# A change to a kernel

A Trainium2 kernel in raw Bass. Each change is traced through the code before it is run; then its result is given, and at the end why.

## The inputs

From the reference program:

~~~python
kernel_name = 'mk_vit_tower_d1_tok_img1024_r4_b172aa'
~~~

The reference program's inputs, by name, type and shape:

~~~text
x: float32 [8, 256, 256, 1]
L0_tok_Wa: float32 [1024, 1]
L0_tok_ba: float32 [1]
L0_tok_Wd1: float32 [3072, 3]
L0_tok_bd1: float32 [3]
L0_tok_Wd2: float32 [12288, 3]
L0_tok_bd2: float32 [3]
L0_tok_Wd3: float32 [49152, 3]
L0_tok_bd3: float32 [3]
L0_attn_A: float32 [64]
L0_attn_Wb: float32 [256, 64]
L0_attn_bb: float32 [64]
L0_attn_Wc: float32 [64, 256]
L0_attn_bc: float32 [256]
L0_attn_Wd: float32 [256, 256]
L0_attn_bd: float32 [256]
L0_attn_Wdelta: float32 [256, 64]
L0_attn_bdelta: float32 [64]
L0_ffn_clip_x: float32 [1]
L0_ffn_clip_down: float32 [1]
L0_ffn_w_gate: float32 [704, 256]
L0_ffn_w_up: float32 [704, 256]
L0_ffn_w_down: float32 [256, 704]
~~~

## The kernel

This version passes the check below. Parts that the changes do not touch are left out, as marked.

~~~python
from contextlib import ExitStack
import concourse.bass as bass
from concourse import mybir
def build_tower(nc, x, dot_weights, mixer_weights, channel_params, row_params, gate_rows, up_rows, down_rows, out):
    fp32, bf16, i16 = mybir.dt.float32, mybir.dt.bfloat16, mybir.dt.int16
    ALU, ACT, AX = mybir.AluOpType, mybir.ActivationFunctionType, mybir.AxisListType
    P = 128
    IMAGES, T, C, _ = x.shape
    HALVES = 2
    B = IMAGES // HALVES
    S = P // B
    R = T // S
    CH = C // P
    HID = P // 2
    INTER = down_rows.shape[2] - HID
    NT = INTER // P
    REST = INTER - NT * P
    TILES = NT + 1
    BLK = 512
    NBLK = HALVES * P * R // BLK
    TPB = BLK // P
    PAIR = B // 2 * T
    QMAX = 127.0
    EPS = 1e-5
    NW = 10
    A_, V_, H_, D_ = range(4)
    REF_ORDER = (H_, V_, D_)
    with ExitStack() as ctx:
        def sb(name, shape, dt=fp32):
            return ctx.enter_context(nc.sbuf_tensor(name, shape, dt))
        def sem(name):
            return ctx.enter_context(nc.semaphore(name))
        class Arena:
            def __init__(self, name, floats):
                self.tensor, self.floats, self.at = sb(name, [P, floats]), floats, 0
            def take(self, shape, dt=fp32, size=4):
                n = 1
                for k in shape[1:]:
                    n *= k
                words = n * size // 4
                v = self.tensor[0:shape[0], self.at:self.at + words]
                self.at += words
                assert self.at <= self.floats
                if dt != fp32:
                    v = v.bitcast(dt)
                names = "abcde"[:len(shape) - 1]
                sizes = dict(zip(names, shape[1:]))
                return v.rearrange(f"p ({' '.join(names)}) -> p {' '.join(names)}", **sizes) if len(names) > 1 else v
            def clear(self):
                self.at = 0
        early = Arena("early", R * C // 4 + R * C // 16 + 2 * HALVES * R * C + 2 * (R * C + R * C // 4 + R * C // 16))
        raw = Arena("raw", 3 * TILES * C * 3 // 2)
# ... lines 53 to 61 left out
        ones = sb("ones", [P, P])
        level_scale = sb("level_scale", [P, 4])
        eps = sb("eps", [P, 1])
        FIRST_LOADS = tuple(slice(r, r + R // 4) for r in range(0, R, R // 4))
# ... lines 66 to 117 left out
        hT = state_mem.take([P, HALVES, PAIR])
        wabs = sb("wabs", [P, 3, TILES])
        wscale = sb("wscale", [P, 3, TILES])
        winv = sb("winv", [P, 3, TILES])
        wg_i = raw.take([P, TILES, C], i16, 2)
        wu_i = raw.take([P, TILES, C], i16, 2)
        wdn_i = raw.take([P, CH, TILES * P], i16, 2)
        wg_q = wg_f[:, 0:TILES // 2, :].rearrange("p t c -> p (t c)").bitcast(bf16).rearrange("p (t c) -> p t c", t=TILES)
        wu_q = wu_f[:, 0:TILES // 2, :].rearrange("p t c -> p (t c)").bitcast(bf16).rearrange("p (t c) -> p t c", t=TILES)
        wdn_q = wdn_f[:, 0:CH // 2, :].rearrange("p a i -> p (a i)").bitcast(bf16).rearrange("p (a i) -> p a i", a=CH)
        wqT = sb("wqT", [P, 36, P], bf16)
        diag = sb("diag", [P, CH, P])
        dn_row = sb("dn_row", [P, C])
        out_row = sb("out_row", [P, C])
        sig = sb("sig", [P, 3, 2])
# ... lines 133 to 136 left out
        xinv = sb("xinv", [P, 1])
        gscale = sb("gscale", [P, 2, TILES])
        state_mem.clear()
        xq_i = state_mem.take([P, HALVES, R, C], i16, 2)
        xq = state_mem.take([P, HALVES, R, C], bf16, 2)
        xqT = state_mem.take([P, NBLK, CH, BLK], bf16, 2)
        NU = NBLK * NT + NBLK // 2
        SIL, UPS = 5, 2
        silu = state_mem.take([P, SIL, BLK])
        early.clear()
        act = early.take([P, NU, BLK])
        amax = sb("amax", [P, NU // 2])
        atop = sb("atop", [P, 1])
        amax1 = sb("amax1", [P, 1])
        ascale = sb("ascale", [P, 1])
        ainv = sb("ainv", [P, 1])
        raw.clear()
        act_i = raw.take([P, NU, BLK], i16, 2)
        up_s = raw.take([P, UPS, BLK])
        middle.clear()
        act_q = middle.take([P, NU, BLK], bf16, 2)
        WARM_NORM, WARM_PROJECT, WARM_FFN, WARM_DOWN, WARM_SCALE = 10, 4, 14, 16, 3
        NPAIR = HALVES * R // 2
        state_mem.clear()
        scaled = state_mem.take([P, 4, 2 * C])
        early.clear()
        res = early.take([P, NPAIR, 2 * C])
        bank = [ctx.enter_context(nc.psum_tensor(f"bank{n}", [P, 512], fp32)) for n in range(8)]
        OWN = [4, 0]
        def own(half, k):
            return bank[OWN[half] + k]
        def xq_bank(k, c):
            n = 6 + c if k == 0 else 6 + (k + 1) % 2
            at = 0 if k == 0 else c * BLK
            return bank[n][:, :].bitcast(bf16)[:, at:at + BLK]
        def down_bank(n, i):
            return bank[0 if (n, i) == (NPAIR - 1, 1) else n]
        x_in = [sem(f"x_in{n}") for n in range(len(FIRST_LOADS) + 1)]
        wT_in = sem("wT_in")
        mixer_in, col_in, rows_sem = sem("mixer_in"), sem("col_in"), sem("rows_sem")
        gate_in, up_in, down_in = sem("gate_in"), sem("up_in"), sem("down_in")
        consts, pool_seq = sem("consts"), sem("pool_seq")
# ... lines 179 to 195 left out
        winv_ready, wi_ready, wq_ready = sem("winv_ready"), sem("wi_ready"), sem("wq_ready")
        wqT_psum, wqT_ready = sem("wqT_psum"), sem("wqT_ready")
        diag_ready, dn_psum = sem("diag_ready"), sem("dn_psum")
# ... lines 199 to 203 left out
        xq_ready, xqT_psum, xqT_ready = sem("xq_ready"), sem("xqT_psum"), sem("xqT_ready")
        gate_done, up_done, silu_ready, act_ready = sem("gate_done"), sem("up_done"), sem("silu_ready"), sem("act_ready")
        amax_ready, ainv_ready = sem("amax_ready"), sem("ainv_ready")
        xqT_dve_ready, up_out, pool_act_ready = sem("xqT_dve_ready"), sem("up_out"), sem("pool_act_ready")
# ... lines 208 to 211 left out
            def __init__(self, engine, semaphore):
                self.engine, self.semaphore, self.n = engine, semaphore, 0
            def mark(self, instruction):
                self.n += 1
                instruction.then_inc(self.semaphore, 1)
                return self.n
            def wait(self, n):
                self.engine.wait_ge(self.semaphore, n)
            def link(self, instruction):
                self.wait(self.mark(instruction))
# ... lines 222 to 231 left out
        UNITS_BY_BLOCK = [sum(1 for _, k0, k1 in units if max(k0, k1 or 0) <= k) for k in range(NBLK)]
        QUANT_ORDER, BLOCK_DONE = [], {}
        for k in range(NBLK):
            if k % 2 == 0:
                QUANT_ORDER.append(unit_of[NT, k])
            QUANT_ORDER += [unit_of[t, k] for t in range(NT)]
            BLOCK_DONE[k] = len(QUANT_ORDER)
        ROUND_ON_DVE = QUANT_ORDER[0:6:2] + QUANT_ORDER[7::3]
        GROUPS = ((0, 1), (1, 0))
        GROUP_ORDER = ((0, 1, 2, 3), (1, 0, 2, 3))
        LAST_ACT_ROWS = 5
        ACT_ROWS = (R, R // 2)
        POOL_PAIRS = (0, 1, 2, 3)
        BLOCKS_BY_UNIT = 2
        POOL_UNITS = range(1, NU - 2, 2)
        def pool_units(n):
            return sum(1 for u in range(n) if u in POOL_UNITS)
        def dve_units(n):
            return n - pool_units(n)
        block = ctx.enter_context(nc.Block())
        @block.sync
# ... lines 253 to 278 left out
        def _(pool):
# ... lines 280 to 304 left out
            def add_bias(half):
                pool.wait_ge(hT_ready, half + 1)
                for n in range(R // 2):
                    rows = h[:, half, 2 * n:2 * n + 2, :]
                    nc.gpsimd.tensor_tensor(rows, rows, bias.unsqueeze(1).to_broadcast([P, 2, C]),
                                            ALU.add).then_inc(biased, 1)
# ... lines 311 to 319 left out
            for m, u in enumerate(POOL_UNITS):
                pool.wait_ge(silu_ready, u + 1)
                pool.wait_ge(up_out, m + 1)
                nc.gpsimd.tensor_tensor(act[:, u, :], up_s[:, m % UPS, :], silu[:, u % SIL, :],
                                        ALU.mult).then_inc(pool_act_ready, 1)
# ... lines 325 to 331 left out
        def _(pe):
            def transpose(dst, src, eye):
                return nc.tensor.transpose(dst, src, eye)
            def keep_warm(count, into):
                for _ in range(count):
                    nc.tensor.matmul(into[:, :], ident16[:, :], restart[:, 0:PAIR // 2].bitcast(bf16), start=True, stop=True)
            def spread(dst, column):
                return transpose(dst, column.to_broadcast([P, P]), ident[:, :])
            def haar_level(n):
# ... lines 341 to 376 left out
            def finest_dots(half, m):
                if half + m == 0:
                    pe.wait_ge(wT_in, 16)
                pe.wait_ge(bT_ready[half], m + 1)
                b = GROUP_ORDER[half][m]
                for r in range(4):
                    nc.tensor.matmul(own(half, 0)[:, 0:3 * S], bandT[:, half, 4 * b + r, :],
                                     wT1[:, b, :, r::4], start=(m + r == 0), stop=(m == 2 and r == 3),
                                     skip_group_check=True)
            def coarse_dots(half):
                lg = own(half, 0)
                pe.wait_ge(bT_ready[half], 4)
                for b in range(3):
                    nc.tensor.matmul(lg[:, 3 * S:6 * S], bandT[:, half, 12 + b, :],
                                     wT2[:, b, :, :], start=(b == 0), stop=(b == 2))
                nc.tensor.matmul(lg[:, 6 * S:10 * S], bandT[:, half, 15, :], wT3[:, :, :],
                                 start=True, stop=True).then_inc(dots_done, 1)
            def logits(half):
                if half == 0:
                    pe.wait_ge(rows_sem, 16)
                    pe.wait_ge(consts, 1)
                pe.wait_ge(part_ready, half + 1)
                lz = own(half, 0)[:, NW * S:NW * S + NW]
                nc.tensor.matmul(lz, same_image[:, :], part[:, half, :], start=True, stop=False)
                nc.tensor.matmul(lz, ones[0:1, :], bias10[:, :], start=False, stop=True).then_inc(logits_done, 1)
            def ffn_weights_transposed():
                for n in range(36):
                    kind, t, c = n // 12, n // 2 % 6, n % 2
                    if n % 12 == 0:
                        pe.wait_ge(wq_ready, kind + 1)
                    if n == 0:
                        pe.wait_ge(mix_added, R // 2)
                    if n == 32:
                        pe.wait_ge(wqT_ready, 1)
                    if kind < 2:
                        src = (wg_q, wu_q)[kind][:, t, c * P:(c + 1) * P]
                    else:
                        src = wdn_q[:, c, t * P:(t + 1) * P]
                    dst = own(0, n // 8 % 4)[:, :].bitcast(bf16)[:, (n % 8) * P:(n % 8 + 1) * P]
                    last = transpose(dst, src, ident16[:, :])
                    if n % 8 == 7 or n == 35:
                        last.then_inc(wqT_psum, 1)
                pe.wait_ge(diag_ready, 1)
                pe.wait_ge(wqT_ready, 2)
                for c in range(CH):
                    last = nc.tensor.matmul(own(0, 1)[:, c * P:(c + 1) * P], ones[:, :], diag[:, c, :],
                                            start=True, stop=True)
                last.then_inc(dn_psum, 1)
            def xn_transposed(half, g):
                for c in range(CH):
                    for i in range(4):
                        r = 4 * g + i
                        if r >= ACT_ROWS[half]:
                            pe.wait_ge(xn_late_ready, r - ACT_ROWS[half] + 1)
                        else:
                            pe.wait_ge(xn_ready, half * R + r + 1)
                        last = transpose(own(half, 2 * g + c)[:, i * P:(i + 1) * P],
                                         xn[:, half, r, c * P:(c + 1) * P], ident[:, :])
                    last.then_inc(xnT_psum, 1)
            def projections(half):
                if half == 0:
                    pe.wait_ge(mixer_in, 16)
                pe.wait_ge(xnT_ready, 4 * half + 4)
                for k, w in enumerate((wdel_t, wb_t)):
                    for pair in range(2):
                        for c in range(CH):
                            last = nc.tensor.matmul(own(half, k)[pair * HID:(pair + 1) * HID, :], w[:, c, :],
                                                    xnT[:, half, c, :].rearrange("p (r q) -> p r q", r=R)[:, :, pair * HID:(pair + 1) * HID],
                                                    start=(c == 0), stop=(c == CH - 1))
                    last.then_inc(proj_done, 1)
            MIX = [2, 3, 0, 1]
            def mix_direct(half, banks):
                for n in banks:
                    if n == 2:
                        pe.wait_ge(relu_ready, half + 1)
                    if n == 3:
                        pe.wait_ge(bbar_ready, half + 1)
                    for i in range(2):
                        for c in range(CH):
                            nc.tensor.matmul(own(half, MIX[n])[:, i * C:(i + 1) * C], xnT[:, half, c, (2 * n + i) * P:(2 * n + i + 1) * P],
                                             wd_t[:, c, :], start=(i == 0 and c == 0), stop=False,
                                             skip_group_check=True)
            def mix_state(half, banks):
                pe.wait_ge(hT_ready, half + 1)
                for n in banks:
                    for i in range(2):
                        dst = own(half, MIX[n])[:, i * C:(i + 1) * C]
                        for pair in range(2):
                            p = slice(pair * HID, (pair + 1) * HID)
                            last = nc.tensor.matmul(dst[p, :], hT[p, half, 2 * n + i::R], wc_t[p, :], start=False,
                                                    stop=True, skip_group_check=True)
                    last.then_inc(mix_done, 1)
            def xq_transposed(k):
                pe.wait_ge(xq_ready, k + 1)
                if k == 0:
                    pe.wait_ge(wqT_ready, 6)
                if k == 1:
                    pe.wait_ge(xqT_ready, 1)
                if k > 1:
                    pe.wait_ge(xqT_dve_ready, k - 1)
                for c in range(CH):
                    dst = xq_bank(k, c)
                    for i in range(TPB):
                        half, r = divmod(k * TPB + i, R)
                        last = transpose(dst[:, i * P:(i + 1) * P],
                                         xq[:, half, r, c * P:(c + 1) * P], ident16[:, :])
                    if c == CH - 1 or k == 0:
                        last.then_inc(xqT_psum, 1)
            def gate_up(u):
                t, k0, k1 = units[u]
                k = max(k0, k1 or 0)
                if k < 2:
                    pe.wait_ge(xqT_dve_ready, k + 1)
                if k != 1:
                    pe.wait_ge(xqT_ready, max(k, 1))
                for kind, done in ((0, gate_done), (1, up_done)):
                    if u >= 3:
                        if kind == 0:
                            pe.wait_ge(silu_ready, u - 2)
                        elif u - 3 in POOL_UNITS:
                            pe.wait_ge(up_out, pool_units(u - 2))
                        else:
                            pe.wait_ge(act_ready, dve_units(u - 2))
                    dst = bank[2 * (u % 3) + kind]
                    for n, k in enumerate((k0,) if k1 is None else (k0, k1)):
                        for c in range(CH):
                            w = wqT[:, 12 * kind + 2 * t + c, :]
                            if k1 is None:
                                last = nc.tensor.matmul(dst[:, :], w, xqT[:, k, c, :], start=(c == 0), stop=(c == CH - 1))
                            else:
                                last = nc.tensor.matmul(dst[n * REST:(n + 1) * REST, :], w[:, 0:REST],
                                                        xqT[:, k, c, :], start=(c == 0), stop=(c == CH - 1))
                    last.then_inc(done, 1)
            wdT = wqT[:, 24:36, :].rearrange("p (t c) n -> p t (c n)", c=CH)
            def down_tile(n, i, t, start, stop):
                k = 2 * n // TPB
                q = (2 * n + i) % TPB
                rows = slice(0, P) if t < NT else slice((k % 2) * REST, (k % 2 + 1) * REST)
                return nc.tensor.matmul(down_bank(n, i)[:, i * C:(i + 1) * C],
                                        act_q[rows, unit_of[t, k], q * P:(q + 1) * P], wdT[rows, t, :],
                                        start=start, stop=stop, skip_group_check=True)
            def down_block(k):
                for m, t in enumerate((NT, *range(NT))):
                    pe.wait_ge(actq_ready, QUANT_ORDER.index(unit_of[t, k]) + 1)
                    for n in range(k * TPB // 2, (k + 1) * TPB // 2):
                        for i in range(2):
                            last = down_tile(n, i, t, start=(m == 0 and i == 0), stop=(m == NT))
                        if m == NT:
                            last.then_inc(down_done, 1)
            def down(n):
                pe.wait_ge(actq_ready, BLOCK_DONE[2 * n // TPB])
                for i in range(2):
                    if (n, i) == (NPAIR - 1, 1):
                        pe.wait_ge(scaled_ready, 1)
                    for t in range(TILES):
                        last = down_tile(n, i, t, start=(t == 0), stop=(t == NT))
                    if i == 1 or n == NPAIR - 1:
                        last.then_inc(down_done, 1)
# ... lines 535 to 559 left out
            for g in GROUPS[0]:
                xn_transposed(0, g)
            keep_warm(WARM_PROJECT, own(1, 3))
            projections(0)
            mix_direct(0, (0, 1))
            xn_transposed(1, GROUPS[1][0])
            mix_direct(0, (2,))
            xn_transposed(1, GROUPS[1][1])
            mix_direct(0, (3,))
            projections(1)
            mix_state(0, range(R // 2))
            mix_direct(1, range(R // 2))
            mix_state(1, range(R // 2))
            ffn_weights_transposed()
            pe.wait_ge(xmax_ready, 1)
            keep_warm(WARM_FFN, own(1, 3))
            pe.wait_ge(xtop_ready, 1)
            spread(own(1, 2)[:, 0:P], xtop[:, 0:1]).then_inc(xtops_psum, 1)
            keep_warm(WARM_SCALE, own(1, 3))
            xq_transposed(0)
            for k in range(NBLK):
                first = UNITS_BY_BLOCK[k - 1] if k else 0
                for u in range(first, UNITS_BY_BLOCK[k]):
                    if u == first + 2 and k + 1 < NBLK:
                        xq_transposed(k + 1)
                    gate_up(u)
            keep_warm(WARM_DOWN, bank[7])
            pe.wait_ge(atop_ready, 1)
            spread(bank[6][:, 0:P], atop[:, 0:1]).then_inc(atops_psum, 1)
            keep_warm(WARM_SCALE, bank[7])
            for k in range(BLOCKS_BY_UNIT):
                down_block(k)
            for n in range(BLOCKS_BY_UNIT * TPB // 2, NPAIR):
                down(n)
        @block.scalar
        def _(sc):
            seq = Steps(sc, act_seq)
            def coefficients():
                sc.wait_ge(col_in, 16)
                seq.mark(nc.scalar.activation(acol[:, 3:4], cols[:, 0:1], ACT.Relu))
                seq.link(nc.scalar.activation(acol[:, 0:1], cols[:, 0:1], ACT.Abs))
                seq.link(nc.scalar.activation(acol[:, 1:2], acol[:, 0:1], ACT.Exp, scale=-1.0))
                nc.scalar.activation(sig[:, 0, :], cols[:, 3:5], ACT.Exp, scale=-1.0).then_inc(clip_e, 1)
                nc.scalar.activation(acol[:, 2:3], acol[:, 1:2], ACT.Ln, bias=1.0).then_inc(acol_parts, 1)
            def bands_out(half, groups):
                for m in groups:
                    sc.wait_ge(bT_psum[half], m + 1)
                    g = GROUP_ORDER[half][m]
                    nc.scalar.activation(bandT[:, half, 4 * g:4 * g + 4, :].rearrange("p n q -> p (n q)"),
                                         own(half, m)[:, :], ACT.Copy).then_inc(bT_ready[half], 1)
            def haar_level_out(n):
                sc.wait_ge(haar_psum, n)
                size = (R * C) >> (2 * n)
                nc.scalar.activation(band[n][:, 1, :, :].rearrange("p b m -> p (b m)"), own(0, n + 1)[:, 0:size],
                                     ACT.Copy).then_inc(haar_out, 1)
            def softmax_exp(half):
                sc.wait_ge(z_ready, half + 1)
                nc.scalar.activation(ez[:, half, :], zc[:, half, :], ACT.Exp).then_inc(ez_ready, 1)
            def scale_vertical(half, levels):
                sc.wait_ge(wts_ready, half + 1)
                for n in levels:
                    nc.scalar.activation(vband[n][:, half, :], band[n][:, half, V_, :], ACT.Copy,
                                         scale=wts[:, half, 3 * n + 1:3 * n + 2]).then_inc(v_ready, 1)
            def quantise_weights(kind):
                if kind == 0:
                    sc.wait_ge(winv_ready, 1)
                if kind < 2:
                    for t in range(TILES):
                        last = nc.scalar.activation((wg_i, wu_i)[kind][:, t, :], (wg_f, wu_f)[kind][:, t, :], ACT.Copy,
                                                    scale=winv[:, kind, t:t + 1])
                else:
                    for c in range(CH):
                        last = nc.scalar.activation(wdn_i[:, c, :], wdn_f[:, c, :], ACT.Copy, scale=winv[:, 2, c:c + 1])
                last.then_inc(wi_ready, 1)
            def ffn_weights_out(groups):
                for g in groups:
                    n = min(8, 36 - 8 * g)
                    sc.wait_ge(wqT_psum, g + 1)
                    nc.scalar.activation(wqT[:, 8 * g:8 * g + n, :].rearrange("p n q -> p (n q)"),
                                         own(0, g % 4)[:, :].bitcast(bf16)[:, 0:n * P], ACT.Copy).then_inc(wqT_ready, 1)
                if 4 in groups:
                    sc.wait_ge(dn_psum, 1)
                    nc.scalar.activation(dn_row[:, :], own(0, 1)[:, 0:C], ACT.Copy).then_inc(wqT_ready, 1)
            def inverse_std(norm, half):
                sc.wait_ge(stats_ready, norm * HALVES + half + 1)
                seq.link(nc.scalar.activation(var[:, norm, half, :], stats[:, norm, half, :, 2], ACT.Ln, bias=eps[:, :],
                                              scale=1.0 / C))
                nc.scalar.activation(rstd[:, norm, half, :], var[:, norm, half, :], ACT.Exp, scale=-0.5).then_inc(rstd_ready, 1)
            def normalise(norm, half, rows):
                sc.wait_ge(nmr_ready, norm * HALVES + half + 1)
                for r in rows:
                    nc.scalar.activation(xn[:, half, r, :], h[:, half, r, :], ACT.Identity,
                                         bias=nmr[:, norm, half, r:r + 1],
                                         scale=rstd[:, norm, half, r:r + 1]).then_inc(xn_ready, 1)
            def xn_out(half):
                for m, g in enumerate(GROUPS[half]):
                    for c in range(CH):
                        k = 2 * g + c
                        sc.wait_ge(xnT_psum, 4 * half + 2 * m + c + 1)
                        nc.scalar.activation(xnT[:, half, c, 4 * g * P:4 * (g + 1) * P], own(half, k)[:, :],
                                             ACT.Copy).then_inc(xnT_ready, 1)
            def softplus(half):
                sc.wait_ge(proj_done, 2 * half + 1)
                z = own(half, 0)[:, :].rearrange("p (r q) -> p q r", r=R)
                images = lambda v: v[:, half, :].rearrange("p (q r) -> p q r", r=R)
                step = seq.mark(nc.scalar.activation(images(za), z, ACT.Abs, bias=cols[:, 2:3]))
                nc.scalar.activation(images(relu), z, ACT.Relu, bias=cols[:, 2:3]).then_inc(relu_ready, 1)
                seq.wait(step)
                seq.link(nc.scalar.activation(za[:, half, :], za[:, half, :], ACT.Exp, scale=-1.0))
                nc.scalar.activation(sp[:, half, :], za[:, half, :], ACT.Ln, bias=1.0).then_inc(sp_ready, 1)
            def decays(half):
                sc.wait_ge(alog_ready, half + 1)
                v = lambda t: t[:, half, :].rearrange("p (a t) -> p a t", t=T)
                nc.scalar.activation(v(edn)[:, :, 1:T], v(alog)[:, :, 0:T - 1], ACT.Exp, scale=-1.0).then_inc(edn_ready, 1)
                nc.scalar.activation(eup[:, half, :], alog[:, half, :], ACT.Exp).then_inc(eup_ready, 1)
            xv = x.rearrange("(h b) (s r) c o -> h (b s) r (c o)", h=HALVES, s=S)
            for n, rows in enumerate(FIRST_LOADS):
                if n % 2:
                    sc.dma_start(xt[:, 0, rows, :], xv[0][:, rows, :]).then_inc(x_in[n], 16)
            nc.scalar.preload_act_table_set("natural_log_exp_and_others")
            sc.wait_ge(own_ready, 1)
            for level, (lo, hi) in enumerate(((0, 3), (3, 6), (6, NW))):
                nc.scalar.activation(strip_mask[:, lo:hi, :], own_strip[:, :].unsqueeze(1).to_broadcast([P, hi - lo, S]),
                                     ACT.Copy, scale=0.5 ** (level + 1)).then_inc(mask_ready, 1)
            sc.wait_ge(ident_ready, 1)
            nc.scalar.activation(minus_ident[:, :], ident[:, :], ACT.Copy, scale=-1.0).then_inc(minus_ready, 1)
            bands_out(0, range(4))
            bands_out(1, (0,))
# ... lines 688 to 693 left out
            coefficients()
            sc.wait_ge(consts, 1)
            inverse_std(0, 0)
            softmax_exp(1)
# ... lines 698 to 708 left out
            quantise_weights(0)
            decays(1)
            quantise_weights(1)
            quantise_weights(2)
            inverse_std(1, 0)
            normalise(1, 0, range(R))
            inverse_std(1, 1)
            normalise(1, 1, range(LAST_ACT_ROWS))
            nc.scalar.preload_act_table_set("silu_and_others")
            ffn_weights_out(range(5))
            def xq_out(k):
                sc.wait_ge(xqT_psum, k + 2)
                nc.scalar.activation(xqT[:, k, :, :].rearrange("p c t -> p (c t)"),
                                     bank[6 + (k + 1) % 2][:, :].bitcast(bf16), ACT.Copy).then_inc(xqT_ready, 1)
            sc.wait_ge(xinv_ready, 1)
            nc.scalar.activation(xq_i[:, 0, TPB:R, :], xn[:, 0, TPB:R, :], ACT.Copy, scale=xinv[:, :]).then_inc(xqi_ready, 1)
            sc.wait_ge(xqT_psum, 1)
            nc.scalar.activation(xqT[:, 0, 0, :], xq_bank(0, 0), ACT.Copy).then_inc(xqT_ready, 1)
            sc.wait_ge(gscale_ready, 1)
            for u, (t, k0, k1) in enumerate(units):
                if u - 2 in UNITS_BY_BLOCK[0:2]:
                    xq_out(2 + UNITS_BY_BLOCK.index(u - 2))
                sc.wait_ge(gate_done, u + 1)
                if u >= SIL:
                    if u - SIL in POOL_UNITS:
                        sc.wait_ge(pool_act_ready, pool_units(u - SIL + 1))
                    else:
                        sc.wait_ge(act_ready, dve_units(u - SIL + 1))
                nc.scalar.activation(silu[:, u % SIL, :], bank[2 * (u % 3)][:, :], ACT.Silu,
                                     scale=gscale[:, 0, t:t + 1]).then_inc(silu_ready, 1)
                if u in POOL_UNITS:
                    sc.wait_ge(up_done, u + 1)
                    m = pool_units(u)
                    if m >= UPS:
                        sc.wait_ge(pool_act_ready, m - UPS + 1)
                    nc.scalar.activation(up_s[:, m % UPS, :], bank[2 * (u % 3) + 1][:, :], ACT.Copy,
                                         scale=gscale[:, 1, t:t + 1]).then_inc(up_out, 1)
            sc.wait_ge(ainv_ready, 1)
            for u in QUANT_ORDER:
                if u not in ROUND_ON_DVE:
                    nc.scalar.activation(act_i[:, u, :], act[:, u, :], ACT.Copy, scale=ainv[:, :]).then_inc(acti_ready, 1)
        @block.vector
        def _(dve):
            seq = Steps(dve, dve_seq)
# ... lines 753 to 757 left out
                def across(src, rr):
                    tt(lh[:, 0, rr, :], src[:, rr, 0::2], src[:, rr, 1::2], ALU.add)
                    return seq.mark(tt(lh[:, 1, rr, :], src[:, rr, 0::2], src[:, rr, 1::2], ALU.subtract))
                def down(first, end):
                    for op, lo in ((ALU.subtract, H_), (ALU.add, A_)):
                        for k in range(2):
                            last = tt(dst[:, lo + k, first // 2:end // 2, :], lh[:, k, first:end:2, :],
                                      lh[:, k, first + 1:end:2, :], op)
                    return last
# ... lines 767 to 779 left out
            def across_second():
                dve.wait_ge(x_in[-1], 16)
                tt(lohi[0][:, 0, :, :], xt[:, 1, :, 0::2], xt[:, 1, :, 1::2], ALU.add)
                return seq.mark(tt(lohi[0][:, 1, :, :], xt[:, 1, :, 0::2], xt[:, 1, :, 1::2], ALU.subtract))
            def down_second(op, lo):
                dst = band[0][:, 1, :, :].rearrange("p b (r c) -> p b r c", c=C // 2)
                for k in range(2):
                    last = tt(dst[:, lo + k, :, :], lohi[0][:, k, 0::2, :], lohi[0][:, k, 1::2, :], op)
                return last
            def own_strips(half):
                if half == 0:
                    dve.wait_ge(consts, 1)
                    dve.wait_ge(mask_ready, 3)
                    nc.vector.tensor_copy(ident16[:, :], ident[:, :])
                dve.wait_ge(dots_done, half + 1)
                seq.link(tt(picked[:, half, :, :].rearrange("p j s -> p (j s)"), own(half, 0)[:, 0:NW * S],
                            strip_mask[:, :, :].rearrange("p j s -> p (j s)"), ALU.mult))
                nc.vector.tensor_reduce(part[:, half, :], picked[:, half, :, :], AX.X, ALU.add).then_inc(part_ready, 1)
            def shifted_logits(half):
                dve.wait_ge(logits_done, half + 1)
                lz = own(half, 0)[:, NW * S:NW * S + NW]
                l9 = lz[:, 0:9].rearrange("p (l j) -> p l j", j=3)
                seq.mark(ts(zc[:, half, 9:10], lz[:, 9:10], -1.0, None, ALU.mult))
                seq.link(nc.vector.tensor_reduce(top[:, half, :], l9, AX.X, ALU.max))
                tt(zc[:, half, 0:9].rearrange("p (l j) -> p l j", j=3), l9,
                   top[:, half, :].unsqueeze(2).to_broadcast([P, 3, 3]), ALU.subtract).then_inc(z_ready, 1)
            def band_weights(half):
                dve.wait_ge(ez_ready, half + 1)
                e9 = ez[:, half, 0:9].rearrange("p (l j) -> p l j", j=3)
                seq.mark(ts(den[:, half, 3:4], ez[:, half, 9:10], 1.0, None, ALU.add))
                seq.link(nc.vector.tensor_reduce(den[:, half, 0:3], e9, AX.X, ALU.add))
                seq.link(nc.vector.reciprocal(rden[:, half, :], den[:, half, :]))
                seq.link(tt(rscl[:, half, :], rden[:, half, :], level_scale[:, :], ALU.mult))
                tt(wts[:, half, :].rearrange("p (l j) -> p l j", j=3), e9,
                   rscl[:, half, 0:3].unsqueeze(2).to_broadcast([P, 3, 3]), ALU.mult).then_inc(wts_ready, 1)
                dve.wait_ge(wts_ready, half + 1)
                seq.mark(ts(avg3[:, half, :], band[2][:, half, A_, :], rscl[:, half, 3:4], None, ALU.mult))
                seq.link(ts(wneg[:, half, :], wts[:, half, :], -1.0, None, ALU.mult))
# ... lines 818 to 833 left out
            def moments(norm, half, n):
                last = nc.vector.bn_stats(stats[:, norm, half, 2 * n:2 * n + 2, :].rearrange("p r k -> p (r k)"),
                                          h[:, half, 2 * n:2 * n + 2, :].rearrange("p r c -> p c r"))
                if n == R // 2 - 1:
                    last.then_inc(stats_ready, 1)
            def centre(norm, half):
                dve.wait_ge(rstd_ready, norm * HALVES + half + 1)
                stt(nmr[:, norm, half, :], stats[:, norm, half, :, 1], -1.0, rstd[:, norm, half, :],
                    ALU.mult, ALU.mult).then_inc(nmr_ready, 1)
            def normalise_rows(norm, half, rows):
                dve.wait_ge(nmr_ready, norm * HALVES + half + 1)
                for r in rows:
                    ts(xn[:, half, r, :], h[:, half, r, :], rstd[:, norm, half, r:r + 1], nmr[:, norm, half, r:r + 1], ALU.mult,
                       ALU.add).then_inc(xn_late_ready, 1)
            def small_coefficients():
                dve.wait_ge(acol_parts, 1)
                seq.link(tt(acol[:, 4:5], acol[:, 2:3], acol[:, 3:4], ALU.add))
                ts(acol[:, 4:5], acol[:, 4:5], -1.0, None, ALU.mult).then_inc(acol_ready, 1)
                dve.wait_ge(clip_e, 1)
                seq.link(ts(sig[:, 1, :], sig[:, 0, :], 1.0, None, ALU.add))
                seq.link(nc.vector.reciprocal(sig[:, 2, :], sig[:, 1, :]))
                seq.link(ts(sig[:, 2, :], sig[:, 2, :], 1.0 / QMAX, None, ALU.mult))
            def weight_maxima(kind):
                if kind < 2:
                    dve.wait_ge((gate_in, up_in)[kind], 16)
                    src = (wg_f, wu_f)[kind][:, :, :]
                    dst = wabs[:, kind, :]
                else:
                    dve.wait_ge(down_in, 16)
                    src, dst = wdn_f[:, :, 0:INTER], wabs[:, 2, 0:CH]
                return seq.mark(nc.vector.tensor_reduce(dst, src, AX.X, ALU.max, apply_absolute_value=True))
            def weight_scales(step):
                seq.wait(step)
                for kind, n in ((0, TILES), (1, TILES), (2, CH)):
                    step = seq.mark(ts(wscale[:, kind, 0:n], wabs[:, kind, 0:n], 1.0 / QMAX, None, ALU.mult))
                seq.wait(step)
                for kind, n in ((0, TILES), (1, TILES), (2, CH)):
                    last = nc.vector.reciprocal(winv[:, kind, 0:n], wscale[:, kind, 0:n])
                last.then_inc(winv_ready, 1)
                for c in range(CH):
                    last = ts(diag[:, c, :], ident[:, :], wscale[:, 2, c:c + 1], None, ALU.mult)
                last.then_inc(diag_ready, 1)
            def clamp_weights(kind):
                dve.wait_ge(wi_ready, kind + 1)
                src, dst = ((wg_i, wg_q), (wu_i, wu_q), (wdn_i, wdn_q))[kind]
                ts(dst[:, :, :], src[:, :, :], QMAX, -QMAX - 1.0, ALU.min, ALU.max).then_inc(wq_ready, 1)
            def step_size(half):
                dve.wait_ge(sp_ready, half + 1)
                dve.wait_ge(relu_ready, half + 1)
                tt(delta[:, :], relu[:, half, :], sp[:, half, :], ALU.add).then_inc(delta_ready, 1)
            def state_input(half):
                dve.wait_ge(delta_ready, half + 1)
                dve.wait_ge(proj_done, 2 * half + 2)
                images = lambda v: v.rearrange("p (q r) -> p q r", r=R)
                stt(images(bbar[:, half, :]), own(half, 1)[:, :].rearrange("p (r q) -> p q r", r=R), cols[:, 1:2],
                    images(delta[:, :]), ALU.add, ALU.mult).then_inc(bbar_ready, 1)
            def log_decay(half):
                dve.wait_ge(delta_ready, half + 1)
                seq.link(nc.vector.tensor_tensor_scan(csum[:, :], restart[:, :], delta[:, :], 0.0,
                                                      ALU.mult, ALU.add))
                if half == 0:
                    dve.wait_ge(acol_ready, 1)
                ts(alog[:, half, :], csum[:, :], acol[:, 4:5], -20.0, ALU.mult, ALU.max).then_inc(alog_ready, 1)
            def state(half):
                dve.wait_ge(edn_ready, half + 1)
                dve.wait_ge(bbar_ready, half + 1)
                seq.link(tt(bsh[:, :], bbar[:, half, :], edn[:, half, :], ALU.mult))
                seq.link(nc.vector.tensor_tensor_scan(hs[:, :], restart[:, :], bsh[:, :], 0.0,
                                                      ALU.mult, ALU.add))
                dve.wait_ge(eup_ready, half + 1)
                tt(hT[:, half, :], eup[:, half, :], hs[:, :], ALU.mult).then_inc(hT_ready, 1)
            def add_mix(half, pairs):
                for n in pairs:
                    dve.wait_ge(mix_done, half * R // 2 + n + 1)
                    dve.wait_ge(biased, half * R // 2 + n + 1)
                    rows = h[:, half, 2 * n:2 * n + 2, :].rearrange("p r c -> p (r c)")
                    tt(rows, own(half, (2, 3, 0, 1)[n])[:, :], rows, ALU.add).then_inc(mix_added, 1)
                    dve.wait_ge(mix_added, half * R // 2 + n + 1)
                    moments(1, half, n)
            def maximum(half, k, rows):
                return nc.vector.tensor_reduce(xmax[:, k:k + 1], xn[:, half, rows, :].rearrange("p r c -> p (r c)"), AX.X,
                                               ALU.max, apply_absolute_value=True)
# ... lines 916 to 950 left out
            state_input(1)
            add_mix(0, (0,))
            state(1)
            clamp_weights(0)
            add_mix(0, (1,))
            add_mix(0, (2, 3))
            clamp_weights(1)
            clamp_weights(2)
            add_mix(1, (0,))
            centre(1, 0)
            add_mix(1, (1, 2, 3))
            dve.wait_ge(xn_ready, sum(ACT_ROWS) + R)
            maximum(0, 0, slice(0, R // 2)).then_inc(xmax_ready, 1)
            centre(1, 1)
            normalise_rows(1, 1, range(LAST_ACT_ROWS, R))
            dve.wait_ge(xn_late_ready, R - ACT_ROWS[1] + R - LAST_ACT_ROWS)
            maximum(1, 1, slice(LAST_ACT_ROWS, R)).then_inc(xmax_ready, 1)
# ... lines 968 to 978 left out
            def quantise_input(k):
                half, g = divmod(k, R // TPB)
                rows = slice(g * TPB, (g + 1) * TPB)
                if k == 1:
                    dve.wait_ge(xqi_ready, 1)
                else:
                    seq.link(ts(xq_i[:, half, rows, :], xn[:, half, rows, :], xinv[:, 0:1], None, ALU.mult))
                ts(xq[:, half, rows, :], xq_i[:, half, rows, :], QMAX, -QMAX - 1.0, ALU.min, ALU.max).then_inc(xq_ready, 1)
            quantise_input(0)
            ts(gscale[:, :, :], wscale[:, 0:2, :], xscale[:, 0:1], None, ALU.mult).then_inc(gscale_ready, 1)
# ... lines 989 to 993 left out
            def pair_maximum(m):
                dve.wait_ge(act_ready, dve_units(2 * m + 2))
                if pool_units(2 * m + 2):
                    dve.wait_ge(pool_act_ready, pool_units(2 * m + 2))
                nc.vector.tensor_reduce(amax[:, m:m + 1], act[:, 2 * m:2 * m + 2, :].rearrange("p a t -> p (a t)"),
                                        AX.X, ALU.max, apply_absolute_value=True).then_inc(amax_ready, 1)
            for u, (t, k0, k1) in enumerate(units):
                if u not in POOL_UNITS:
                    dve.wait_ge(silu_ready, u + 1)
                    dve.wait_ge(up_done, u + 1)
                    stt(act[:, u, :], bank[2 * (u % 3) + 1][:, :], gscale[:, 1, t:t + 1], silu[:, u % SIL, :],
                        ALU.mult, ALU.mult).then_inc(act_ready, 1)
                if u == 0:
                    quantise_input(3)
                    dve.wait_ge(xqT_psum, 3)
                    nc.vector.tensor_copy(xqT[:, 1, :, :].rearrange("p c t -> p (c t)"),
                                          bank[6][:, :].bitcast(bf16)).then_inc(xqT_dve_ready, 1)
                if u % 2 and u >= 3:
                    pair_maximum(u // 2 - 1)
            pair_maximum(NU // 2 - 1)
            dve.wait_ge(amax_ready, NU // 2)
            nc.vector.tensor_reduce(atop[:, :], amax[:, :], AX.X, ALU.max).then_inc(atop_ready, 1)
            dve.wait_ge(atops_psum, 1)
            seq.link(nc.vector.tensor_reduce(amax1[:, :], bank[6][:, 0:P], AX.X, ALU.max))
            seq.link(tt(ascale[:, :], amax1[:, :], sig[:, 2, 1:2], ALU.mult))
            nc.vector.reciprocal(ainv[:, :], ascale[:, :]).then_inc(ainv_ready, 1)
            dve.wait_ge(ainv_ready, 1)
            def clamp(u):
                ts(act_q[:, u, :], act_i[:, u, :], QMAX, -QMAX - 1.0, ALU.min, ALU.max).then_inc(actq_ready, 1)
            def residual(n, first, tiles):
                half, g = divmod(n, R // 2)
# ... lines 1025 to 1035 left out
            def slot_free(n):
                if n >= 4 and n - 4 in POOL_PAIRS:
                    dve.wait_ge(res_ready, POOL_PAIRS.index(n - 4) + 1)
            def scaled_pair(n):
                dve.wait_ge(down_done, n + 1)
                slot_free(n)
                residual(n, 0, 2)
            rounded, on_act = {}, 0
            for m, u in enumerate(QUANT_ORDER + [None]):
                if u in ROUND_ON_DVE:
                    rounded[u] = seq.mark(ts(act_i[:, u, :], act[:, u, :], ainv[:, 0:1], None, ALU.mult))
                if m:
                    v = QUANT_ORDER[m - 1]
                    if v in rounded:
                        seq.wait(rounded[v])
                    else:
                        on_act += 1
                        dve.wait_ge(acti_ready, on_act)
                    clamp(v)
                    if m == BLOCK_DONE[0]:
                        seq.link(ts(out_row[:, :], dn_row[:, :], ascale[:, 0:1], None, ALU.mult))
                    for n in range(TPB // 2):
                        if m == BLOCK_DONE[NBLK - 2] + 2 * n:
                            scaled_pair(n)
            for n in range(TPB // 2, NPAIR - 1):
                scaled_pair(n)
            dve.wait_ge(down_done, NPAIR)
# ... lines 1063 to 1066 left out
def laid_out(i):
    import numpy as np
    P, C, HID = 128, 256, 64
# ... lines 1070 to 1077 left out
    def by_channel(w):
        return np.asarray(w).reshape(2, P, -1).transpose(1, 0, 2).reshape(P, -1)
    mixer_weights = np.concatenate([by_channel(i["L0_attn_Wdelta"]), by_channel(i["L0_attn_Wb"]),
                                    by_channel(i["L0_attn_Wd"]), np.tile(np.asarray(i["L0_attn_Wc"]), (2, 1))], 1)
    per_channel = [np.tile(np.asarray(i[n]), P // len(i[n]))
                   for n in ("L0_attn_A", "L0_attn_bb", "L0_attn_bdelta", "L0_ffn_clip_x", "L0_ffn_clip_down")]
    rows = [np.asarray(i[n]) for n in ("L0_attn_bc", "L0_attn_bd", "L0_tok_bd3", "L0_tok_bd2", "L0_tok_bd1", "L0_tok_ba")]
    def by_tile(w):
        w = np.asarray(w)
        return np.concatenate([w, w[-HID:]]).reshape(-1, P, C).transpose(1, 0, 2)
    down = np.asarray(i["L0_ffn_w_down"])
    down = np.concatenate([down, down[:, -HID:]], 1).reshape(2, P, -1).transpose(1, 0, 2)
    return {"x": np.asarray(i["x"]), "dot_weights": dot_weights, "mixer_weights": mixer_weights,
            "channel_params": np.stack(per_channel, 1), "row_params": np.tile(np.concatenate(rows), (3, 1)),
            "gate_rows": by_tile(i["L0_ffn_w_gate"]), "up_rows": by_tile(i["L0_ffn_w_up"]), "down_rows": down}
def kernel(**inputs):
# ... lines 1094 to 1098 left out
    for name, a in laid_out(inputs).items():
        a = np.ascontiguousarray(a)
        arrays[f"in_{name}"] = a
        args.append(nc.dram_tensor(f"in_{name}", a.shape, mybir.dt.from_np(a.dtype), kind="ExternalInput").ap())
    shape = inputs["x"].shape[:3]
    args.append(nc.dram_tensor("out", shape, mybir.dt.float32, kind="ExternalOutput").ap())
# ... lines 1105 to 1107 left out
~~~

## The check

Each version is built for the chip and then run in the instruction-level simulator with its race detector on. The run must end, and the outputs must be finite and agree with the reference within bounds. A version can fail by a data race, a semaphore race, a deadlock, NaN or inf, wrong values, a read of memory that it has not written, or a refusal by the build. The simulator fills memory that was never written with NaN and refuses most reads of bytes that still belong to an earlier tile. The race detector takes semaphore waits and drains, with what follows from them, as order. Queue order serves between TensorE's matmuls and transposes, except in the row-tile case below; on another engine it does not order a compute instruction's write after an earlier compute instruction's read, whatever the distance. It also counts as data races, when nothing orders them, two engines on one PSUM bank and 32-partition quadrant, reads included; two matmuls from different row tiles of one tiling mode into one bank and quadrant; and two Pool instructions in which different Q7 cores both read or both write the same 16 partitions, the cores being counted from each operand's start partition. A wait on an engine's compute instruction covers its earlier compute instructions. Most reads of SBUF or PSUM bytes last written under another tensor's name are refused, padding included.

## Change 1, to the kernel above

~~~diff
--- before.py
+++ after.py
@@ -155,7 +155,7 @@
         up_s = raw.take([P, UPS, BLK])
         middle.clear()
         act_q = middle.take([P, NU, BLK], bf16, 2)
-        WARM_NORM, WARM_PROJECT, WARM_FFN, WARM_DOWN, WARM_SCALE = 10, 4, 14, 16, 3
+        WARM_NORM, WARM_PROJECT, WARM_FFN, WARM_DOWN, WARM_SCALE = 10, 4, 11, 12, 3
         NPAIR = HALVES * R // 2
         state_mem.clear()
         scaled = state_mem.take([P, 4, 2 * C])
@@ -169,6 +169,9 @@
             n = 6 + c if k == 0 else 6 + (k + 1) % 2
             at = 0 if k == 0 else c * BLK
             return bank[n][:, :].bitcast(bf16)[:, at:at + BLK]
+        def wqT_bank(g):
+            return (own(0, 0), own(0, 1), own(0, 2), bank[7], bank[2])[g]
+        DN_BANK = bank[3]
         def down_bank(n, i):
             return bank[0 if (n, i) == (NPAIR - 1, 1) else n]
         x_in = [sem(f"x_in{n}") for n in range(len(FIRST_LOADS) + 1)]
@@ -243,6 +246,7 @@
         ACT_ROWS = (R, R // 2)
         POOL_PAIRS = (0, 1, 2, 3)
         BLOCKS_BY_UNIT = 2
+        CLAMP_UNIT = 8
         POOL_UNITS = range(1, NU - 2, 2)
         def pool_units(n):
             return sum(1 for u in range(n) if u in POOL_UNITS)
@@ -399,27 +403,25 @@
                 lz = own(half, 0)[:, NW * S:NW * S + NW]
                 nc.tensor.matmul(lz, same_image[:, :], part[:, half, :], start=True, stop=False)
                 nc.tensor.matmul(lz, ones[0:1, :], bias10[:, :], start=False, stop=True).then_inc(logits_done, 1)
-            def ffn_weights_transposed():
-                for n in range(36):
+            def ffn_weights_transposed(groups):
+                for n in range(8 * groups[0], min(8 * groups[-1] + 8, 36)):
                     kind, t, c = n // 12, n // 2 % 6, n % 2
                     if n % 12 == 0:
                         pe.wait_ge(wq_ready, kind + 1)
                     if n == 0:
                         pe.wait_ge(mix_added, R // 2)
-                    if n == 32:
-                        pe.wait_ge(wqT_ready, 1)
                     if kind < 2:
                         src = (wg_q, wu_q)[kind][:, t, c * P:(c + 1) * P]
                     else:
                         src = wdn_q[:, c, t * P:(t + 1) * P]
-                    dst = own(0, n // 8 % 4)[:, :].bitcast(bf16)[:, (n % 8) * P:(n % 8 + 1) * P]
+                    dst = wqT_bank(n // 8)[:, :].bitcast(bf16)[:, (n % 8) * P:(n % 8 + 1) * P]
                     last = transpose(dst, src, ident16[:, :])
                     if n % 8 == 7 or n == 35:
                         last.then_inc(wqT_psum, 1)
+            def down_scales_spread():
                 pe.wait_ge(diag_ready, 1)
-                pe.wait_ge(wqT_ready, 2)
                 for c in range(CH):
-                    last = nc.tensor.matmul(own(0, 1)[:, c * P:(c + 1) * P], ones[:, :], diag[:, c, :],
+                    last = nc.tensor.matmul(DN_BANK[:, c * P:(c + 1) * P], ones[:, :], diag[:, c, :],
                                             start=True, stop=True)
                 last.then_inc(dn_psum, 1)
             def xn_transposed(half, g):
@@ -469,7 +471,7 @@
             def xq_transposed(k):
                 pe.wait_ge(xq_ready, k + 1)
                 if k == 0:
-                    pe.wait_ge(wqT_ready, 6)
+                    pe.wait_ge(wqT_ready, 3)
                 if k == 1:
                     pe.wait_ge(xqT_ready, 1)
                 if k > 1:
@@ -570,7 +572,7 @@
             mix_state(0, range(R // 2))
             mix_direct(1, range(R // 2))
             mix_state(1, range(R // 2))
-            ffn_weights_transposed()
+            ffn_weights_transposed((0, 1, 2))
             pe.wait_ge(xmax_ready, 1)
             keep_warm(WARM_FFN, own(1, 3))
             pe.wait_ge(xtop_ready, 1)
@@ -583,9 +585,15 @@
                     if u == first + 2 and k + 1 < NBLK:
                         xq_transposed(k + 1)
                     gate_up(u)
-            keep_warm(WARM_DOWN, bank[7])
+            pe.wait_ge(silu_ready, NU - 2)
+            pe.wait_ge(up_out, len(POOL_UNITS))
+            pe.wait_ge(xqT_ready, NBLK - 1)
+            ffn_weights_transposed((3, 4))
+            down_scales_spread()
+            keep_warm(WARM_DOWN, bank[6])
             pe.wait_ge(atop_ready, 1)
             spread(bank[6][:, 0:P], atop[:, 0:1]).then_inc(atops_psum, 1)
+            pe.wait_ge(wqT_ready, 6)
             keep_warm(WARM_SCALE, bank[7])
             for k in range(BLOCKS_BY_UNIT):
                 down_block(k)
@@ -636,10 +644,10 @@
                     n = min(8, 36 - 8 * g)
                     sc.wait_ge(wqT_psum, g + 1)
                     nc.scalar.activation(wqT[:, 8 * g:8 * g + n, :].rearrange("p n q -> p (n q)"),
-                                         own(0, g % 4)[:, :].bitcast(bf16)[:, 0:n * P], ACT.Copy).then_inc(wqT_ready, 1)
-                if 4 in groups:
-                    sc.wait_ge(dn_psum, 1)
-                    nc.scalar.activation(dn_row[:, :], own(0, 1)[:, 0:C], ACT.Copy).then_inc(wqT_ready, 1)
+                                         wqT_bank(g)[:, :].bitcast(bf16)[:, 0:n * P], ACT.Copy).then_inc(wqT_ready, 1)
+            def down_scales_out():
+                sc.wait_ge(dn_psum, 1)
+                nc.scalar.activation(dn_row[:, :], DN_BANK[:, 0:C], ACT.Copy).then_inc(wqT_ready, 1)
             def inverse_std(norm, half):
                 sc.wait_ge(stats_ready, norm * HALVES + half + 1)
                 seq.link(nc.scalar.activation(var[:, norm, half, :], stats[:, norm, half, :, 2], ACT.Ln, bias=eps[:, :],
@@ -712,10 +720,11 @@
             quantise_weights(2)
             inverse_std(1, 0)
             normalise(1, 0, range(R))
+            ffn_weights_out((0, 1))
             inverse_std(1, 1)
             normalise(1, 1, range(LAST_ACT_ROWS))
+            ffn_weights_out((2,))
             nc.scalar.preload_act_table_set("silu_and_others")
-            ffn_weights_out(range(5))
             def xq_out(k):
                 sc.wait_ge(xqT_psum, k + 2)
                 nc.scalar.activation(xqT[:, k, :, :].rearrange("p c t -> p (c t)"),
@@ -743,6 +752,8 @@
                         sc.wait_ge(pool_act_ready, m - UPS + 1)
                     nc.scalar.activation(up_s[:, m % UPS, :], bank[2 * (u % 3) + 1][:, :], ACT.Copy,
                                          scale=gscale[:, 1, t:t + 1]).then_inc(up_out, 1)
+            ffn_weights_out((3, 4))
+            down_scales_out()
             sc.wait_ge(ainv_ready, 1)
             for u in QUANT_ORDER:
                 if u not in ROUND_ON_DVE:
@@ -955,10 +966,8 @@
             add_mix(0, (1,))
             add_mix(0, (2, 3))
             clamp_weights(1)
-            clamp_weights(2)
-            add_mix(1, (0,))
             centre(1, 0)
-            add_mix(1, (1, 2, 3))
+            add_mix(1, range(R // 2))
             dve.wait_ge(xn_ready, sum(ACT_ROWS) + R)
             maximum(0, 0, slice(0, R // 2)).then_inc(xmax_ready, 1)
             centre(1, 1)
@@ -1010,6 +1019,8 @@
                                           bank[6][:, :].bitcast(bf16)).then_inc(xqT_dve_ready, 1)
                 if u % 2 and u >= 3:
                     pair_maximum(u // 2 - 1)
+                if u == CLAMP_UNIT:
+                    clamp_weights(2)
             pair_maximum(NU // 2 - 1)
             dve.wait_ge(amax_ready, NU // 2)
             nc.vector.tensor_reduce(atop[:, :], amax[:, :], AX.X, ALU.max).then_inc(atop_ready, 1)
@@ -1053,6 +1064,7 @@
                         dve.wait_ge(acti_ready, on_act)
                     clamp(v)
                     if m == BLOCK_DONE[0]:
+                        dve.wait_ge(wqT_ready, 6)
                         seq.link(ts(out_row[:, :], dn_row[:, :], ascale[:, 0:1], None, ALU.mult))
                     for n in range(TPB // 2):
                         if m == BLOCK_DONE[NBLK - 2] + 2 * n:
~~~

### Trace

1. The hunks in order.
- Warm-up counts: WARM_FFN becomes 11 and WARM_DOWN becomes 12.
- `wqT_bank(g)` gives banks 4, 5, 6, 7, 2, and DN_BANK is bank 3.
- CLAMP_UNIT is 8.
- `ffn_weights_transposed(groups)` takes groups and loses its two `wqT_ready` waits. `down_scales_spread` is split off.
- `xq_transposed(0)` waits for `wqT_ready` 3 instead of 6.
- PE runs groups 0 to 2 before the FFN, and groups 3, 4 and the scales after it. Three waits precede them, and `wqT_ready` 6 comes before the last warm-up.
- Scalar: the evacuations are split the same way, with `down_scales_out` after the unit loop.
- Vector: `clamp_weights(2)` moves from before `add_mix(1, ...)` to after unit 8, and `centre(1, 0)` moves ahead of all of `add_mix(1, ...)`.
- Vector waits for `wqT_ready` 6 before reading `dn_row`.

2. Sizes. C = 256 gives CH = 2. The 36 transposes are 3·TILES·CH, so TILES = 6 and NT = 5. Four-row groups in two GROUPS give R = 8. Then NBLK = 4, TPB = 4, NU = 22 and NPAIR = 8. POOL_UNITS is 1, 3, ..., 19, ten units.

3. Do the early groups deadlock? PE group 0 needs `wq_ready` 1 and `mix_added` 4. Group 1 (n = 8..15) meets n = 12 and needs `wq_ready` 2. Vector issues `clamp_weights(0)`, `add_mix(0, ...)` and `clamp_weights(1)` before anything of `add_mix(1, ...)`. Scalar reaches `ffn_weights_out((0, 1))` after `normalise(1, 0, ...)`, which needs `centre(1, 0)`, also ahead of `add_mix(1, ...)`. Group 2 ends at n = 23, so it never needs `wq_ready` 3. No cycle appears.

4. Early banks. Groups 0 to 2 write banks 4, 5, 6. `xq_transposed(0)` writes banks 6 and 7 after `pe.wait_ge(wqT_ready, 3)`, which covers Scalar's read of bank 6. Unit 2 writes banks 4 and 5 later on the same PE queue, so those evacuations are covered by the same wait.

5. Late banks. Unit 19 has 19 % 3 = 1, so it uses banks 2 and 3. `silu_ready` 20 covers its gate read, and `up_out` 10 covers its up read, as unit 19 is the tenth pool unit. Units 20 and 21 use banks 4, 5 and 0, 1, which group 3 (bank 7), group 4 (bank 2) and the scales (bank 3) do not touch. Bank 7 last held block 2 and bank 6 block 3. `xqT_ready` counts one for block 0's first half, then blocks 2 and 3, making 3 = NBLK - 1. Both are free.

6. Late semaphores. `wqT_ready` reaches 5 after the five groups and 6 after `down_scales_out`. PE waits for 6 before overwriting bank 7 and before the down matmuls, and Vector waits for 6 before `dn_row`. Group 3 meets n = 24 and waits for `wq_ready` 3, which Vector gives after unit 8. Scalar waits for `wqT_psum` 4 and 5 before `ainv_ready`, while PE needs nothing from that later point. This does not hang.

7. Does the source `wdn_q` survive until the late transposes? It overlays the first half of `wdn_f`. `act_i` may overlay it, but its writes follow `ainv`, and Vector reaches that after `atops_psum`, whose increment PE issues after the transposes. Those reads are ordered.

8. Does `wdn_i` survive until unit 8? It comes from `raw`, whose size is 3·6·256·3/2 = 6912 floats. `wg_i`, `wu_i` and `wdn_i` take 6·256·2/4 = 768 floats each, 2304 in all. The three fp32 weight arrays need 4608, and 4608 + 2304 = 6912 exactly. The takes of `wg_f`, `wu_f` and `wdn_f` are left out, but `raw`'s size fits them ahead of the integer buffers. `wdn_i` is then words 6144..6912.

9. After `raw.clear()`, `act_i` takes 22·512·2/4 = 5632 words and `up_s` takes 1024, words 5632..6656. Slot 0 is 5632..6144, inside `wu_i` and clear of `wdn_i`. Slot 1 is 6144..6656, the first 512 words of `wdn_i`. Formerly `clamp_weights(2)` had read `wdn_i` before any unit ran, so the overlay was safe.

10. Which units write slot 1? Slot is m % 2 with m = `pool_units(u)`. Unit 1 has m = 0, slot 0. Unit 3 has m = 1, slot 1. Unit 7 has m = 3, slot 1. Unit 11 has m = 5, slot 1. So units 3 and 7 have already replaced integer weights with fp32 `up_s` values when Vector issues `clamp_weights(2)` after unit 8. Vector's `silu_ready` 9 covers those Scalar writes, so these two are ordered, but the clamp reads wrong contents.

11. Is unit 11's slot 1 write ordered after the clamp's read? Scalar at unit 11 waits for `gate_done` 12, then `act_ready` `dve_units(7)` = 4, `up_done` 12, and `pool_act_ready` 4, which is unit 7's product. PE's unit 11 waits for `silu_ready` 9 and, as unit 8 is not a pool unit, `act_ready` `dve_units(9)` = 5. That fifth increment is unit 8's `stt`, issued on Vector before `clamp_weights(2)`. Nothing there waits for `wq_ready` 3 or a later Vector instruction. The block transposes wait for `xq_ready` and `xqT_dve_ready`; the printed late increments of these come at unit 0. Scalar may therefore write words 6144..6656 while Vector still reads them. This is an unordered write after read across two engines.

12. Remaining place: unit 10's Vector product would cover the clamp, but PE asks for it (`act_ready` 6) only at unit 13. That is too late for unit 11.

13. Weighing. The bank moves and counts hold. The deferred clamp leaves `wdn_i` live under `up_s` slot 1. Its contents are already damaged, which would give wrong down projections at the final comparison. The missing order between the clamp's read and unit 11's `up_s` write is met earlier, in the run itself, by the race detector. The forecast is a data race in `raw`, with wrong values behind it. The remaining doubt is the unprinted placement of the fp32 weights.

Verdict before the run: it fails with a data race (chance of passing: 4 in 100).

### Result

The version failed with a data race.

~~~text
RaceCondition: Single-core race (core 0)
WRITE(raw) without proper synchronization with prior op READ(raw) which is DVE instruction #190, but this WRITE is only synchronized with DVE instructions through #189.
Prior Instruction I-1483 : DVE TensorScalarPtr wait:S[wi_ready]>=3 out=[dt.bfloat16@raw_set+6144:[[13824, 128], [1, 1536]]] in=[dt.int16@raw_set+12288:[[13824, 128], [1, 1536]], 127, -128] op0=AluOpType.min reverse0=False op1=AluOpType.max reverse1=False apply_transpose=False is_tensor_scalar_addr=False is_scalar_tensor_tensor=False is_tensor_tensor_scan=False negate_second_output=False  update:S[wq_ready]++1
Current Instruction I-1073 : ACT Activation wait:S[pool_act_ready]>=4 out=[dt.float32@raw_set+6144:[[6912, 128], [1, 512]]] in=[dt.float32@bank5_set:[[512, 128], [1, 512]], 0, dt.float32@gscale_set+6:[[12, 128], [1, 1]], 0] func=ActivationFunctionType.Copy  update:S[up_out]++1
~~~

## Trying a fix

Steps 9 to 11 found it: I-1483 is `clamp_weights(2)`, reading int16 12288, word 6144; I-1073 is unit 11's `up_s` write there. A wait would leave overwritten weights. `up_s` needs dead words; `wdn_q` sits at bf16 6144, word 3072, so words 0..1024 serve.

~~~diff
--- before.py
+++ after.py
@@ -152,6 +152,6 @@
         ainv = sb("ainv", [P, 1])
         raw.clear()
+        up_s = raw.take([P, UPS, BLK])
         act_i = raw.take([P, NU, BLK], i16, 2)
-        up_s = raw.take([P, UPS, BLK])
         middle.clear()
         act_q = middle.take([P, NU, BLK], bf16, 2)
~~~

`up_s` takes words 0..1024 and `act_i` 1024..6656, the same total. The gate and up weights likely lying there are transposed in groups 0 to 2, before the `gate_done` that unit 1 awaits. `act_i` still covers `wdn_q` and most of `wdn_i`, but is written only after `ainv_ready`, behind the late transposes. `wdn_i` thus stays whole for the clamp at unit 8. The remaining doubt is a hidden second fault in left-out lines, which weighs little. Chance of passing: 88 in 100.

The patched version passed the check.

The pass confirms that the read of `wdn_i` and the `up_s` writes no longer meet; the patched version was not run on a chip. The patch cures the fault by exchanging the two takes: it adds no wait, and the clamp stays behind unit 8, so nothing of the change is given up. That words 0..1024 hold dead weights rests on left-out takes. Each fp32 array fills 1536 words, so only the first of them can lie there, not both the gate and the up weights. Before the patch `act_i` ended at word 5632 and did not reach `wdn_i`; it covers most of it only now.

## Why change 1 failed

The rule is the stated check: a write needs semaphore waits or drains that order it after another engine's earlier read of the same bytes. In the passing kernel the clamp ran before `gscale_ready`, for which Scalar waits ahead of every unit.

A chip would be harmed too. The engines synchronise only through semaphores (the Trainium skill, architecture overview). Even without the race, the clamp would read fp32 values in place of weights (not run).

The trace in hindsight. The forecast was right. Steps 8 to 11 decided it, and they hold: the word sums, slot 1 at unit 11, and `act_ready` 5 stopping at the product of unit 8. Step 8 rested on left-out takes of the fp32 weights. The message supports it, since the clamp writes where `wdn_f` would start. The second fault, contents destroyed by units 3 and 7, is real by the code, but the failing run stopped at the race, before any comparison could show wrong values. The patched version has neither fault, since `up_s` no longer shares words with `wdn_i`.

To carry over. When a read of an overlaid arena buffer is moved later, recount the word ranges taken after `clear()` and find, for each later writer of those words, both whether it already ran and which wait orders it after the read.
